# A change to a kernel

A Trainium2 kernel in raw Bass. Each change is traced through the code before it is run; then its result is given, and at the end why.

## The inputs

From the reference program:

~~~python
kernel_name = 'mk_perceiver_d1_seqx_r2_f1a7f1'
~~~

The reference program's inputs, by name, type and shape:

~~~text
x: float32 [2, 512, 512]
ctx_1024: float32 [2, 8192, 512]
_lenS2: int32 [2]
L0_xattn_W: float32 [512, 512]
L0_xattn_b: float32 [512]
L0_attn_W_attn: float32 [512, 1536]
L0_attn_W_proj: float32 [512, 512]
L0_ffn_norm_gamma: float32 [512]
L0_ffn_slot_norm_gamma: float32 [512]
L0_ffn_slot_embeds: float32 [8, 256, 512]
L0_ffn_w1: float32 [8, 512, 2048]
L0_ffn_b1: float32 [8, 2048]
L0_ffn_w2: float32 [8, 2048, 512]
L0_ffn_b2: float32 [8, 512]
~~~

## The kernel

This version passes the check below. Parts that the changes do not touch are left out, as marked.

~~~python
from contextlib import ExitStack
import concourse.bass as bass
from concourse import mybir
ALU = mybir.AluOpType
ACT = mybir.ActivationFunctionType
AX = mybir.AxisListType
F32 = mybir.dt.float32
F16 = mybir.dt.float16
BF16 = mybir.dt.bfloat16
I32 = mybir.dt.int32
P = 128
D = 512
DC = D // P
B = 2
NQ = 512
QT = NQ // P
T = B * QT
NK = 8192
KT = NK // P
CT = 4
KC = KT // CT
H = 16
HD = D // H
E = 8
ES = 256
M = E * ES
HID = 2048
HC = HID // 512
MC = M // 512
UP = 32.0
# ... lines 31 to 46 left out
N_CTX = B * 2 * KC
N_WO, N_WQ, N_WK, N_WV, N_WP = range(N_CTX, N_CTX + 5)
N_EXP = N_CTX + 5
GROUPS = B * MC
COMBINED = [[], []] + [[c] for c in range(MC)] + [[c, c + 1] for c in range(MC, GROUPS, 2)]
# ... lines 52 to 58 left out
def program(nc, x, ctx_stream, square_stream, expert_stream, lens, xattn_b, gamma, slot_gamma,
            slot_embeds, b1, b2, consts, out):
    with ExitStack() as ctx:
        def sb(name, shape, dt):
            return ctx.enter_context(nc.sbuf_tensor(name, shape, dt))
        def sem(name):
            return ctx.enter_context(nc.semaphore(name))
        def dram(name, shape, dt):
            return nc.dram_tensor(name, shape, dt, kind="Internal").ap()
        psum = ctx.enter_context(nc.psum_tensor("psum", [P, 8, 512], F32))
        S = sb("S", [P, KT, 512], F32)
        A = sb("A", [P, 16, 512], F32)
        raw = sb("raw", [P, 2, CT * 512], F32)
        whi = sb("whi", [P, 2, CT, 512], F16)
        wlo = sb("wlo", [P, 2, CT, 512], F16)
# ... lines 74 to 81 left out
        lens_i = sb("lens_i", [P, B], I32)
        lens_f = sb("lens_f", [P, B], F32)
# ... lines 84 to 88 left out
        one16 = sb("one16", [P, 2], F16)
# ... lines 90 to 94 left out
        table = sb("table", [P, B], F32)
# ... lines 96 to 101 left out
        row_part = sb("row_part", [P, MC, QT], F32)
        row_bias = sb("row_bias", [P, B, QT], F32)
        row_sum = sb("row_sum", [P, B, QT, MC], F32)
# ... lines 105 to 111 left out
        def view(buf, at, n, dt, *dims):
            v = buf[:, at:at + n, :].rearrange("p a b -> p (a b)")
            if dt != F32:
                v = v.bitcast(dt)
            names = "abc"[:len(dims)]
            if len(dims) > 1:
                v = v.rearrange(f"p ({' '.join(names)}) -> p {' '.join(names)}", **dict(zip(names, dims)))
            return v
        def flat(v):
            return v.rearrange("p a n -> p (a n)")
        NH = B * H
        qT = [view(A, 4 * i, 4, F16, DC, T * P) for i in range(2)]
        pp = [[view(A, 8 + 4 * u + 2 * i, 2, F16, CT, 512) for i in range(2)] for u in range(2)]
        x_nat = [view(S, 16, 4, F32, QT, 512), view(A, 12, 4, F32, QT, 512)]
        resid = view(S, 0, 8, F32, T, 512)
        tT = [view(S, 8 + 4 * i, 4, F16, DC, T * P) for i in range(2)]
        nat = view(S, 16, 8, F32, T, 512)
        q_stack = view(S, 24, 16, F16, B, H, NQ)
        k_stack = view(S, 40, 16, F16, B, H, NQ)
# ... lines 131 to 137 stand in the diff
        prob_t = [a_flat[:, (2 + u) * NB:(3 + u) * NB] for u in range(2)]
        prob_16 = [[a_flat[:, (4 + u) * NB:(5 + u) * NB].bitcast(F16)[:, i * NB:(i + 1) * NB]
                    for i in range(2)] for u in range(2)]
        xn_nat = [view(S, 24 + 4 * i, 4, F16, T, 512) for i in range(2)]
        snT = [view(S, 48 + 8 * i, 8, F16, DC, M) for i in range(2)]
        L = view(S, 32, 16, F32, MC, QT, 512)
        se_nat = [view(S, at, 8, F32, M // P // 2, 512) for at in (24, 40)]
        disp = view(A, 0, 4, F32, QT, 512)
        disp_16 = [[view(A, 4 + 4 * u + 2 * i, 2, F16, QT, 512) for i in range(2)] for u in range(2)]
        comb = view(A, 12, 4, F32, QT, 512)
        slots = view(S, 16, 4, F32, DC, 512)
        slots_16 = view(S, 20, 4, F16, 2, DC, 512)
        comb_16 = [whi[:, 0, :, :], wlo[:, 0, :, :]]
        e_slots = [view(S, 8 + 4 * u, 4, F16, 2, DC, 512) for u in range(2)]
        e_comb = [view(S, 16 + 4 * u, 4, F16, 2, 4, 512) for u in range(2)]
        hid = view(S, 24, 4, F32, CT, 512)
        hid_16 = [[view(S, 28 + 4 * u + 2 * i, 2, F16, CT, 512) for i in range(2)] for u in range(2)]
        eo = view(S, 56, 4, F32, 4, 512)
        eo_16 = [view(S, 44 + 2 * i, 2, F16, 4, 512) for i in range(2)]
        b2_rows = view(S, 48, 8, F32, E, 512)
        b1_cols = run_max[:, 0:E * HID // P]
        o_scratch = dram("o_scratch", [P, QT * 512], F32)
        slots_dram = dram("slots_dram", [E, P, 2, DC, B, ES], F16)
        comb_dram = dram("comb_dram", [E, P, 2, B, 2, NQ], F16)
# ... lines 162 to 166 left out
        x_loaded = [sem(f"x_loaded{b}") for b in range(B)]
# ... lines 168 to 174 left out
        rows_ready = sem("rows_ready")
# ... lines 176 to 187 left out
        tile_shifted = sem("tile_shifted")
# ... lines 189 to 243 left out
        e_slots_in = [sem(f"e_slots_in{u}") for u in range(2)]
        e_comb_in = [sem(f"e_comb_in{u}") for u in range(2)]
        hid_done = sem("hid_done")
# ... lines 247 to 252 stand in the diff
        comb_kept = sem("comb_kept")
        stored = sem("stored")
        block = ctx.enter_context(nc.Block())
        TURN_X, TURN_O, TURN_HN, TURN_Y = (range(T * i, T * (i + 1)) for i in range(4))
# ... lines 257 to 259 left out
        TURN_XN = [4 * T + late.index(("xn", t)) for t in range(T)]
        TURN_BANK = [n % 4 for n in range(5 * T)] + [2 + n % 2 for n in range(len(late) - T)]
        def beside(g):
            tiles = range(QT * (g + 1), QT * (g + 2))
            return ("sn", tiles) if g + 1 < MC else ("xn", range(QT, T)) if g + 1 == MC else ("", range(0))
        ROWS_X, ROWS_HN, ROWS_XN = 0, T, 2 * T
        SCORE_BANKS = [(0, [(0, 0), (2, P)]), (1, [(1, 0)]), (2, [(3, 0)])]
# ... lines 267 to 273 stand in the diff
            x_rows = x.rearrange("b (t p) d -> p (b t) d", p=P)
            def load(u, src):
                sp.dma_start(raw[:, u, :], src).then_inc(raw_loaded[u], 16)
# ... lines 277 to 286 left out
            sp.wait_ge(split_lo, N_WO - 1)
            load(N_WO % 2, square_stream[0])
            sp.wait_ge(p_lo, KC * (B - 1) + 2)
            sp.wait_ge(sum_kept, (KT + 1) * (B - 1) + 1 + 2 * CT)
# ... lines 291 to 294 left out
            sp.wait_ge(p_lo, KC * B - 1)
            sp.wait_ge(sum_kept, (KT + 1) * B - CT)
# ... lines 297 to 299 left out
            load(N_WQ % 2, square_stream[N_WQ - N_WO])
# ... lines 301 to 303 left out
            for n in (N_WK, N_WV, N_WP):
                sp.wait_ge(split_lo, n - 1)
                load(n % 2, square_stream[n - N_WO])
            for w, (stack, done, parts) in enumerate(((q_stack, q_stacked, (0, 0, 1, 1)),
                                                      (k_stack, k_stacked, (0, 1, 0, 1)))):
                sp.wait_ge(qkv_lo, T * (w + 1))
                if w:
                    sp.wait_ge(split_lo, N_EXP - 1)
# ... lines 312 to 321 stand in the diff
                sp.dma_start(se_nat[i], slot_embeds[half, :].rearrange("(t p) d -> p t d", p=P)).then_inc(se_loaded, 16)
            sp.wait_ge(split_lo, N_EXP)
            load((N_EXP + 1) % 2, expert_stream[1])
# ... lines 325 to 333 left out
            def store_combine(g):
                b, mc = divmod(g, MC)
                sp.wait_ge(comb_lo, 4 * (g + 1))
                for part in range(2):
                    sp.dma_start(comb_dram[2 * mc:2 * mc + 2, :, part, b, :, :].rearrange("e p m n -> p e (m n)"),
                                 comb_16[part].rearrange("p (e m) n -> p e (m n)", e=2)).then_inc(comb_moved, 16)
            def store_slots(g):
                b, mc = divmod(g, MC)
                sp.wait_ge(slot_lo, g + 1)
                for e in range(2 * mc, 2 * mc + 2):
                    for part in range(2):
                        sp.dma_start(slots_dram[e, :, part, :, b, :],
                                     slots_16[:, part, :, (e % 2) * ES:(e % 2 + 1) * ES]
                                     ).then_inc(slot_moved if e else first_moved, 16)
            for g in range(GROUPS):
# ... lines 349 to 354 left out
                if g == GROUPS - 2:
                    sp.wait_ge(first_moved, 32 * B)
                    sp.wait_ge(logit_mm, QT * GROUPS)
# ... lines 358 to 361 left out
            store_slots(GROUPS - 1)
            def expert_loads(e, u, first=False, last=False):
                for s in range(3 if first else 2, 8 if last else 10):
# ... lines 365 to 367 left out
                    if s == 3 and first:
                        sp.wait_ge(slot_moved, 64 * GROUPS - 32 * B)
                        sp.wait_ge(comb_moved, 32 * GROUPS)
# ... lines 371 to 373 left out
                    if s == 8:
                        if not first:
                            sp.wait_ge(comb_mm, T * e)
                        load_expert(e + 1, 1 - u, "comb")
            expert_loads(0, 0, first=True)
            with sp.Fori(0, E // 2 - 1) as i:
                expert_loads(2 * i + 1, 1)
                expert_loads(2 * i + 2, 0)
            expert_loads(E - 1, 1, last=True)
            out_rows = out.rearrange("b (t p) d -> p (b t) d", p=P)
            for t in range(T):
                sp.wait_ge(comb_kept, T * (E - 1) + t + 1)
# ... lines 386 to 388 left out
        def _(pool):
            for b in range(B):
# ... lines 391 to 401 left out
                if b == 0:
                    pool.wait_ge(o_ready, QT)
                    pool.dma_start(o_scratch, flat(S[:, KT - QT:KT, :])).then_inc(o_moved, 16)
            with pool.Fori(0, NH // 2) as i:
                for u in range(2):
                    pool.wait_ge(head_hi, 2 * i + u + 1)
                    nc.gpsimd.tensor_tensor(prob_16[u][1], prob_t[u], prob_16[u][0],
                                            ALU.subtract).then_inc(head_lo, 1)
# ... lines 410 to 414 left out
            for g in range(GROUPS):
                pool.wait_ge(slot_hi, g + 1)
                nc.gpsimd.tensor_tensor(slots_16[:, 1, :, :], slots, slots_16[:, 0, :, :],
                                        ALU.subtract).then_inc(slot_lo, 1)
        @block.scalar
        def _(act):
            def hi_part(pair, u):
# ... lines 422 to 425 left out
                nc.scalar.activation(flat(whi[:, u, :, :]), raw[:, u, :], ACT.Copy, scale=UP).then_inc(split_hi, 1)
# ... lines 427 to 432 left out
            def turn_hi(order, tiles, dst, scale):
                for t in tiles:
                    act.wait_ge(turned, order[t] + 1)
                    nc.scalar.activation(dst[:, :, t * P:(t + 1) * P],
                                         psum[:, TURN_BANK[order[t]], :].rearrange("p (c n) -> p c n", c=DC),
                                         ACT.Copy, scale=scale).then_inc(turned_hi, 1)
            square_root(0)
            hi_part(0, 0)
            turn_hi(TURN_X, range(0, QT), qT[0], UP)
            square_root(1)
            act.wait_ge(setup_done, 3)
            for b in range(B):
# ... lines 445 to 451 left out
                def probabilities(i, u):
# ... lines 453 to 455 left out
                    s = S[:, bass.ds(CT * j, CT), :]
# ... lines 457 to 461 left out
                    nc.scalar.activation(pp[u][0], s, ACT.Copy).then_inc(p_hi, 1)
                start += KC // 2
                nc.scalar.activation(table[:, b:b + 1], exp_up[:, 0:1], ACT.Exp)
                if b:
                    act.wait_ge(products, products_after(N_CTX // B - 1))
                for k in range(CT):
                    head_of = tile_shifted if k < CT - 1 else shifted
                    act.wait_ge(head_of, (CT - 1) * b + k + 1 if k < CT - 1 else KC * b + 1)
                    last = nc.scalar.activation(S[:, k, :], S[:, k, :], ACT.Exp, bias=exp_up[:, 0:1],
# ... lines 471 to 477 left out
                    nc.scalar.activation(pp[0][0][:, k, :], S[:, k, :], ACT.Copy).then_inc(
                        tile_hi if k < CT - 1 else p_hi, 1)
                hi_part(start, 1)
                if b == 0:
                    turn_hi(TURN_X, range(QT, T), qT[0], UP)
# ... lines 483 to 487 left out
                    probabilities(i, 1)
                    hi_part(i + 1, 0)
# ... lines 490 to 497 stand in the diff
                if len(dst.shape) == 3:
                    src = src.rearrange("p (h d) -> p h d", h=H)
                nc.scalar.activation(dst, src, ACT.Copy, scale=1.0 / UP).then_inc(qkv_hi, 1)
            for w, n in enumerate((N_WQ, N_WK)):
                for t in range(T):
# ... lines 503 to 509 stand in the diff
                b, k = divmod(t, QT)
                qkv_high(N_WV, t, v_nat[0][:, b * H:(b + 1) * H, k, :])
                if t == 0:
                    hi_part(N_WP // 2, N_WP % 2)
            def head_exponentials(g, u):
                for n, (bank, tiles) in enumerate(SCORE_BANKS):
# ... lines 516 to 518 left out
                    for q, at in tiles:
                        c, width = SCORE_COL[q], (q + 1) * P
                        last = nc.scalar.activation(
                            prob[u][:, PROB_AT[q]:PROB_AT[q] + width], psum[:, bank, at:at + width], ACT.Exp,
                            bias=head_bias[:, u, c:c + 1], scale=DOWN / HD ** 0.5,
                            accum_out=head_sum[:, u, q:q + 1])
                    last.then_inc(head_exp, 1)
            def head_high(g, u):
# ... lines 527 to 529 left out
                nc.scalar.activation(prob_16[u][0], prob_t[u], ACT.Copy).then_inc(head_hi, 1)
            act.wait_ge(q_stacked, STACKED)
            act.wait_ge(k_stacked, STACKED)
# ... lines 533 to 543 left out
            turn_hi(TURN_Y, range(T), tT[0], UP)
            hi_part(N_EXP // 2, N_EXP % 2)
            n_squares = [0]
            def squares(tiles, first):
                for n, rows in enumerate(tiles):
                    n_squares[0] += 1
                    nc.scalar.activation(bcast[:, :], rows, ACT.Square,
                                         accum_out=sq_sum[:, first + n:first + n + 1]).then_inc(squares_ready, 1)
                    act.wait_ge(squares_ready, n_squares[0])
                cols = slice(first, first + len(tiles))
# ... lines 554 to 560 left out
            def scale_slots(i):
                act.wait_ge(sn_factors, i + 1)
                for t in range(4 * i, 4 * i + 4):
                    rows = se_nat[t // 8][:, t % 8, :]
                    nc.scalar.activation(rows, rows, ACT.Copy, scale=sq_rec[:, T + t:T + t + 1]).then_inc(sn_scaled, 1)
# ... lines 566 to 572 left out
            turn_hi(TURN_SN, range(0, QT), snT[0], UP)
            scale_slots(2)
            turn_hi(TURN_XN, range(0, QT), tT[0], UP)
# ... lines 576 to 581 left out
            def disp_high(g):
# ... lines 583 to 587 left out
                nc.scalar.activation(disp_16[g % 2][0], disp, ACT.Copy).then_inc(disp_hi, 1)
# ... lines 589 to 598 left out
            def combine_high(g):
                if g:
                    act.wait_ge(comb_moved, 32 * g)
                for m in range(4):
                    act.wait_ge(comb_turned, 4 * g + m + 1)
                    nc.scalar.activation(comb_16[0][:, m, :], psum[:, 2 + m % 2, :], ACT.Copy).then_inc(comb_hi, 1)
            def slots_high(g):
                act.wait_ge(slot_kept, 4 * g + 4)
                if g:
                    act.wait_ge(first_moved, 32 * ((g - 1) // MC + 1))
                    act.wait_ge(slot_moved, 64 * g - 32 * ((g - 1) // MC + 1))
                nc.scalar.activation(slots_16[:, 0, :, :], slots, ACT.Copy).then_inc(slot_hi, 1)
            def keep_logits(g, rows):
                b, mc = divmod(g, MC)
                if b:
                    act.wait_ge(disp_shift, g - MC + 1)
                    act.wait_ge(comb_exp, g - MC + 1)
# ... lines 616 to 619 left out
            def tokens_high(b):
                for t in range(QT * b, QT * (b + 1)):
                    act.wait_ge(rows_ready, ROWS_XN + t + 1)
                    nc.scalar.activation(xn_nat[0][:, t, :], nat[:, t, :], ACT.Copy, scale=UP).then_inc(xn_hi, 1)
            for g in range(-2, GROUPS):
                combined = COMBINED[g] if g >= 0 else []
# ... lines 626 to 637 left out
                if g + 2 < GROUPS:
# ... lines 639 to 644 left out
                if 0 <= g + 1 < GROUPS:
                    disp_high(g + 1)
                for c in combined[:1]:
                    combine_high(c)
                for c in combined[1:]:
                    combine_exp(c)
                    combine_high(c)
            slots_high(GROUPS - 1)
            def chunk_high(e, s):
# ... lines 654 to 656 left out
                nc.scalar.activation(flat(whi[:, n % 2, :, :]), raw[:, n % 2, :], ACT.Copy, scale=UP).then_inc(split_hi, 1)
            def hidden(e, hc, s):
                q = HC * e + hc
                first = isinstance(q, int) and q == 0
                if not first:
# ... lines 662 to 668 left out
                nc.scalar.activation(hid_16[hc % 2][0], hid, ACT.Copy, scale=UP).then_inc(hid_hi, 1)
            def out_high(e):
                act.wait_ge(eo_kept, 4 * e + 4)
                if not (isinstance(e, int) and e == 0):
                    act.wait_ge(comb_mm, T * e)
                nc.scalar.activation(eo_16[0], eo, ACT.Copy).then_inc(eo_hi, 1)
            def expert(e, first=False, last=False):
                chunk_high(e, 2)
                if not first:
                    out_high(e - 1)
# ... lines 679 to 690 left out
            act.wait_ge(comb_moved, 32 * GROUPS)
            chunk_high(0, 1)
            act.wait_ge(bias_loaded, 32)
            hidden(0, 0, 0)
            expert(0, first=True)
# ... lines 696 to 702 stand in the diff
            def link(ins):
                steps[0] += 1
                ins.then_inc(dve_step, 1)
                dve.wait_ge(dve_step, steps[0])
            def lo_part(pair, u):
                dve.wait_ge(split_hi, 2 * pair + u + 1)
                nc.vector.scalar_tensor_tensor(flat(wlo[:, u, :, :]), raw[:, u, :], UP, flat(whi[:, u, :, :]),
                                               ALU.mult, ALU.subtract).then_inc(split_lo, 1)
# ... lines 711 to 715 left out
            def layernorm(dst, src, b, done):
# ... lines 717 to 726 left out
                for t in tiles:
                    nc.vector.tensor_scalar(dst[:, t % QT, :], src[:, t % QT, :], mean_var[:, t, 0:1], rstd[:, t:t + 1],
                                            ALU.subtract, ALU.mult).then_inc(done, 1)
            def turn_lo(order, tiles, dst, hi, scale):
                for t in tiles:
                    dve.wait_ge(turned_hi, order[t] + 1)
                    nc.vector.scalar_tensor_tensor(
                        dst[:, :, t * P:(t + 1) * P],
                        psum[:, TURN_BANK[order[t]], :].rearrange("p (c n) -> p c n", c=DC), scale,
                        hi[:, :, t * P:(t + 1) * P], ALU.mult, ALU.subtract).then_inc(turned_lo, 1)
# ... lines 737 to 739 left out
            def layernorm_x(b):
# ... lines 741 to 743 left out
                layernorm(x_nat[b], x_nat[b], b, rows_ready)
# ... lines 745 to 747 left out
            turn_lo(TURN_X, range(0, QT), qT[1], qT[0], UP)
# ... lines 749 to 753 left out
            for b in range(B):
                link(nc.vector.tensor_scalar(qneg[:, :], cst[:, C_QPOS:C_QPOS + NQ], lens_f[:, b:b + 1],
# ... lines 756 to 760 left out
                def keep_scores(i, u, k):
                    tile = CT * (2 * i + u - 2 * KC * b) + k
                    dve.wait_ge(products, 4 * (2 * i + u) + k + 1)
                    nc.vector.scalar_tensor_tensor(
                        flat(S[:, bass.ds(tile, 1), :]), qneg[:, :],
                        kmask[:, bass.ds(tile, 1)], psum[:, k, :], ALU.mult, ALU.add).then_inc(scores_kept, 1)
                def keep_maximum(i, u, k):
                    tile = CT * (2 * i + u - 2 * KC * b) + k
                    dve.wait_ge(scores_kept, KT * b + tile + 1)
                    dve.wait_ge(max_kept, (KT + 1) * b + tile + 1)
                    nc.vector.tensor_tensor(run_max[:, :], run_max[:, :], flat(S[:, bass.ds(tile, 1), :]),
                                            ALU.max).then_inc(max_kept, 1)
                nc.vector.memset(run_max[:, :], -3.0e38).then_inc(max_kept, 1)
                start = b * N_CTX // 4
                with dve.Fori(start, start + KC // 2) as i:
                    for u in range(2):
# ... lines 777 to 792 stand in the diff
                    if k < CT - 1:
                        dve.wait_ge(tile_hi, (CT - 1) * b + k + 1)
                    else:
                        dve.wait_ge(p_hi, KC * b + 1)
                    nc.vector.tensor_tensor(pp[0][1][:, k, :], S[:, k, :], pp[0][0][:, k, :],
                                            ALU.subtract).then_inc(tile_lo if k < CT - 1 else p_lo, 1)
                def shift(i, u):
                    s = S[:, bass.ds(CT * (2 * i + u - KC * (2 * b + 1)), CT), :]
                    nc.vector.tensor_tensor(s, s, bcast[:, :].unsqueeze(1).broadcast_to([P, CT, 512]),
                                            ALU.subtract).then_inc(shifted, 1)
                def p_low(i, u):
                    j = 2 * i + u - KC * (2 * b + 1)
                    dve.wait_ge(p_hi, KC * b + j + 1)
                    nc.vector.tensor_tensor(pp[u][1], S[:, bass.ds(CT * j, CT), :], pp[u][0],
                                            ALU.subtract).then_inc(p_lo, 1)
# ... lines 808 to 811 left out
                if b == 0:
                    turn_lo(TURN_X, range(QT, T), qT[1], qT[0], UP)
# ... lines 814 to 830 left out
                for q in range(QT):
                    nc.vector.tensor_scalar(S[:, KT - QT + q, :], psum[:, 4 + q, :], rcol[:, q:q + 1], 1.0 / UP,
                                            ALU.mult, ALU.mult).then_inc(o_ready, 1)
            turn_lo(TURN_O, range(T), tT[1], tT[0], UP)
# ... lines 835 to 838 left out
            def keep_projection(n, tiles):
                for t in tiles:
                    dve.wait_ge(products, products_after(n - 1) + t + 1)
                    nc.vector.scalar_tensor_tensor(resid[:, t, :], psum[:, 4 + t % 4, :], DOWN, resid[:, t, :],
                                                   ALU.mult, ALU.add).then_inc(proj_kept, 1)
                    dve.wait_ge(proj_kept, (T if n == N_WP else 0) + t + 1)
                    b = t // QT
# ... lines 846 to 855 stand in the diff
                if len(dst.shape) == 3:
                    src = src.rearrange("p (h d) -> p h d", h=H)
                nc.vector.scalar_tensor_tensor(dst, src, 1.0 / UP, hi, ALU.mult, ALU.subtract).then_inc(qkv_lo, 1)
            for w, n in enumerate((N_WQ, N_WK)):
                for t in range(T):
# ... lines 861 to 867 stand in the diff
                b, k = divmod(t, QT)
                qkv_low(2, t, *(v_nat[i][:, b * H:(b + 1) * H, k, :] for i in (1, 0)))
# ... lines 870 to 879 left out
            def head_negate(g, u, n):
# ... lines 881 to 883 left out
                nc.vector.tensor_scalar(head_bias[:, u, cols], head_max[:, u, cols], -DOWN / HD ** 0.5, EXP_UP,
# ... lines 885 to 892 left out
            def head_keep(g, u):
                dve.wait_ge(head_rec_ready, g + 1)
                dve.wait_ge(head_y, g + 1)
                nc.vector.scalar_tensor_tensor(
                    y_nat[:, :, bass.ds(g, 1), :].rearrange("p q a d -> p (q a) d"),
                    psum[:, 6 + u, 0:QT * HD].rearrange("p (q d) -> p q d", q=QT), 1.0 / UP,
                    head_rec[:, u, :].unsqueeze(2).broadcast_to([P, QT, HD]), ALU.mult, ALU.mult).then_inc(head_kept, 1)
# ... lines 900 to 943 left out
            def rms_tokens(b):
                tiles = range(QT * b, QT * (b + 1))
                link(rms_factors(slice(QT * b, QT * (b + 1))))
                for t in tiles:
                    nc.vector.scalar_tensor_tensor(nat[:, t, :], nat[:, t, :], sq_rec[:, t:t + 1],
                                                   run_max[:, :], ALU.mult, ALU.mult).then_inc(rows_ready, 1)
# ... lines 950 to 962 left out
            keep_projection(N_WP, range(T - 1, T))
            turn_lo(TURN_XN, range(0, QT), tT[1], tT[0], UP)
            layernorm_residual(1, z_ready)
            rms_tokens(1)
            def turn_lo_beside(kind, tiles):
                if kind == "sn":
                    turn_lo(TURN_SN, tiles, snT[1], snT[0], UP)
                elif kind == "xn":
                    turn_lo(TURN_XN, tiles, tT[1], tT[0], UP)
            def disp_low(g):
                dve.wait_ge(disp_hi, g + 1)
                nc.vector.tensor_tensor(disp_16[g % 2][1], disp, disp_16[g % 2][0], ALU.subtract).then_inc(disp_lo, 1)
            def tokens_low(b):
                for t in range(QT * b, QT * (b + 1)):
                    dve.wait_ge(xn_hi, t + 1)
                    nc.vector.scalar_tensor_tensor(xn_nat[1][:, t, :], nat[:, t, :], UP, xn_nat[0][:, t, :],
                                                   ALU.mult, ALU.subtract).then_inc(xn_lo, 1)
            def disp_maxima(g):
                mc = g % MC
                nc.vector.tensor_reduce(bcast[:, :], L[:, mc, :, :].rearrange("p q n -> p n q"),
                                        AX.X, ALU.max).then_inc(cmax_ready, 1)
                if g + 1 < GROUPS:
# ... lines 985 to 989 left out
            def row_maxima(g):
                b, mc = divmod(g, MC)
                dve.wait_ge(logit_kept, QT * (g + 1))
                link(nc.vector.tensor_reduce(row_part[:, mc, :], L[:, mc, :, :], AX.X, ALU.max))
                if mc == MC - 1:
# ... lines 995 to 998 left out
            def disp_subtract(g):
                mc = g % MC
# ... lines 1001 to 1003 left out
                nc.vector.tensor_tensor(disp, L[:, mc, :, :],
                                        psum[:, 5, :].unsqueeze(1).broadcast_to([P, QT, 512]),
                                        ALU.subtract).then_inc(disp_shift, 1)
# ... lines 1007 to 1018 left out
            def combine_low(g):
                for m in range(4):
                    dve.wait_ge(comb_hi, 4 * g + m + 1)
                    nc.vector.tensor_tensor(comb_16[1][:, m, :], psum[:, 2 + m % 2, :], comb_16[0][:, m, :],
                                            ALU.subtract).then_inc(comb_lo, 1)
            turn_lo_beside(*beside(0))
            slot_factors(3)
            for g in range(-1, GROUPS):
                if g + 1 < GROUPS:
                    dve.wait_ge(logit_kept, QT * (g + 2))
                    disp_maxima(g + 1)
# ... lines 1030 to 1036 stand in the diff
                    continue
                disp_sums(g)
                keep_slots(g, 0)
# ... lines 1040 to 1042 left out
                keep_slots(g, 2)
                if g + 1 < GROUPS:
                    disp_low(g + 1)
# ... lines 1046 to 1052 stand in the diff
            dve.wait_ge(comb_exp, GROUPS)
            link(nc.vector.tensor_reduce(row_rec[:, :], row_sum[:, :, :, :].rearrange("p b q m -> p (b q) m"),
                                         AX.X, ALU.add))
            link(nc.vector.reciprocal(row_rec[:, :], row_rec[:, :]))
            link(nc.vector.tensor_scalar(row_rec[:, :], row_rec[:, :], 1.0 / UP, None, ALU.mult))
            def chunk_low(e, s):
                n = N_EXP + s
                dve.wait_ge(split_hi, 8 * e + n + 1)
                nc.vector.scalar_tensor_tensor(flat(wlo[:, n % 2, :, :]), raw[:, n % 2, :], UP,
                                               flat(whi[:, n % 2, :, :]), ALU.mult, ALU.subtract).then_inc(split_lo, 1)
            def hidden_low(e, hc):
                dve.wait_ge(hid_hi, HC * e + hc + 1)
                nc.vector.scalar_tensor_tensor(hid_16[hc % 2][1], hid, UP, hid_16[hc % 2][0],
                                               ALU.mult, ALU.subtract).then_inc(hid_lo, 1)
            def keep_out(e):
                for r in range(4):
                    dve.wait_ge(products, products_after(N_EXP - 1) + 4 * (8 * e + (8 if not isinstance(e, int) or e < E - 1 else 7) + 1))
                    nc.vector.scalar_tensor_tensor(eo[:, r, :], psum[:, 4 + r, :], 1.0 / UP,
                                                   flat(b2_rows[:, bass.ds(e, 1), :]), ALU.mult, ALU.add).then_inc(eo_kept, 1)
            def out_low(e):
                dve.wait_ge(eo_hi, e + 1)
                nc.vector.tensor_tensor(eo_16[1], eo, eo_16[0], ALU.subtract).then_inc(eo_lo, 1)
            def keep_combined(e):
                for t in range(T):
                    dve.wait_ge(comb_mm, T * e + t + 1)
                    nc.vector.scalar_tensor_tensor(resid[:, t, :], psum[:, t % 4, :], row_rec[:, t:t + 1],
                                                   resid[:, t, :], ALU.mult, ALU.add).then_inc(comb_kept, 1)
            def expert(e, first=False, last=False):
                if not first:
                    keep_out(e - 1)
                chunk_low(e, 2)
                if not first:
                    out_low(e - 1)
                hidden_low(e, 1)
                chunk_low(e, 3)
                if not first:
# ... lines 1089 to 1102 left out
            link(nc.vector.tensor_scalar(b2_rows, b2_rows, UP, None, ALU.mult))
            expert(0, first=True)
            with dve.Fori(1, E - 1) as e:
# ... lines 1106 to 1112 stand in the diff
            def product(out_, lhs, rhs, start, stop):
                nc.tensor.matmul(out_, lhs[0], rhs[0], start=start, stop=False)
                nc.tensor.matmul(out_, lhs[0], rhs[1], start=False, stop=False)
                return nc.tensor.matmul(out_, lhs[1], rhs[0], start=False, stop=stop)
            def turn(order, tiles, src):
                for t in tiles:
# ... lines 1119 to 1121 left out
                    elif order in (TURN_X, TURN_HN, TURN_XN):
                        first = {id(TURN_X): ROWS_X, id(TURN_HN): ROWS_HN, id(TURN_XN): ROWS_XN}[id(order)]
                        pe.wait_ge(rows_ready, first + t + 1)
# ... lines 1125 to 1127 left out
                    for c in range(DC):
# ... lines 1129 to 1136 left out
            for b in range(B):
                def scores(i, u):
                    j = 2 * i + u - 2 * KC * b
                    pe.wait_ge(split_lo, 2 * i + u + 1)
                    for k in range(CT):
# ... lines 1142 to 1145 left out
                        for c in range(DC):
                            last = product(psum[:, k, :], [x_[:, c, k * P:(k + 1) * P] for x_ in w[u]],
                                           [x_[:, c, b * NQ:(b + 1) * NQ] for x_ in qT], c == 0, c == DC - 1)
# ... lines 1149 to 1157 left out
                    last = nc.tensor.transpose(psum[:, 0, q * P:(q + 1) * P], run_max[:, q * P:(q + 1) * P], ident)
                last.then_inc(stat_mm, 1)
                pe.wait_ge(stat_dve, b + 1)
# ... lines 1161 to 1167 stand in the diff
                    pe.wait_ge(split_lo, 2 * i + u + 1)
                    pe.wait_ge(p_lo, KC * b + j + 1)
                    for q in range(QT):
                        for k in range(CT):
                            done = product(psum[:, 4 + q, :], [x_[:, k, q * P:(q + 1) * P] for x_ in pp[u]],
                                           [x_[:, k, :] for x_ in w[u]], False, last and k == CT - 1)
                        done.then_inc(products, 1)
                def first_values(i):
                    pe.wait_ge(split_lo, 2 * i + 1)
                    for k in range(CT):
# ... lines 1178 to 1181 left out
                        for q in range(QT):
                            done = product(psum[:, 4 + q, :], [x_[:, k, q * P:(q + 1) * P] for x_ in pp[0]],
                                           [x_[:, k, :] for x_ in w[0]], k == 0, False)
                        done.then_inc(products, 1)
# ... lines 1186 to 1197 left out
                for q in range(QT):
                    done = nc.tensor.matmul(psum[:, CT - 1, 2 * q:2 * q + 2], run_sum[:, q * P:(q + 1) * P], ones[:, 0:2],
                                            start=True, stop=True)
                done.then_inc(stat_mm, 1)
            def project(n, order, tiles):
                pe.wait_ge(split_lo, n + 1)
                for t in tiles:
                    pe.wait_ge(turned_lo, order[t] + 1)
                    if t >= 4:
                        pe.wait_ge(proj_kept, (T if n == N_WP else 0) + t - 3)
                    for c in range(DC):
                        last = product(psum[:, 4 + t % 4, :], [x_[:, c, t * P:(t + 1) * P] for x_ in tT],
                                       [x_[:, c, :] for x_ in w[n % 2]], c == 0, c == DC - 1)
                    last.then_inc(products, 1)
            pe.wait_ge(o_loaded, 16)
# ... lines 1213 to 1220 stand in the diff
                pe.wait_ge(split_lo, n + 1)
                for t in range(T):
                    if T * k + t >= 4:
                        pe.wait_ge(qkv_lo, T * k + t - 3)
                    b, f = divmod(t, DC)
                    if n == N_WQ and t == QT:
                        turn(TURN_HN, range(QT, T), rows_of(nat))
                        pe.wait_ge(turned_lo, TURN_HN[T - 1] + 1)
                    for c in range(DC):
                        if n == N_WV:
                            lhs = [x_[:, c, t * P:(t + 1) * P] for x_ in tT]
                            rhs = [x_[:, c, :] for x_ in w[n % 2]]
                        else:
                            lhs = [x_[:, c, f * P:(f + 1) * P] for x_ in w[n % 2]]
                            rhs = [x_[:, c, b * NQ:(b + 1) * NQ] for x_ in tT]
                        last = product(psum[:, 4 + t % 4, :], lhs, rhs, c == 0, c == DC - 1)
                    last.then_inc(products, 1)
            q_heads, k_heads = (s_.rearrange("p b h n -> p (b h n)") for s_ in (q_stack, k_stack))
            def score_head(g, u):
                for n, (bank, tiles) in enumerate(SCORE_BANKS):
                    if not (isinstance(g, int) and g == 0):
                        pe.wait_ge(head_exp, 3 * (g - 1) + n + 1)
                    for q, at in tiles:
                        width = (q + 1) * P
                        nc.tensor.matmul(psum[:, bank, at:at + width], q_heads[:, bass.ds(NQ * g + q * P, P)],
                                         k_heads[:, bass.ds(NQ * g, width)], start=True, stop=False)
# ... lines 1247 to 1261 left out
            def head_out(g, u):
# ... lines 1263 to 1265 left out
                for q in range(QT):
                    for k in range(q + 1):
                        at = BLOCK_AT[k] + (q - k) * P
                        last = product(psum[:, 6 + u, q * HD:(q + 1) * HD],
                                       [x_[:, at:at + P] for x_ in prob_16[u]],
                                       [x_[:, bass.ds(QT * HD * g + k * HD, HD)] for x_ in v_heads], k == 0, k == q)
                last.then_inc(head_y, 1)
            pe.wait_ge(q_stacked, STACKED)
            pe.wait_ge(k_stacked, STACKED)
# ... lines 1275 to 1316 left out
            def logits(g, rows):
                b, mc = divmod(g, MC)
                pe.wait_ge(turned_lo, max(TURN_SN[QT * mc + QT - 1] if b == 0 else 0, TURN_XN[QT * b + QT - 1]) + 1)
                for q in rows:
                    if QT * g + q >= 2:
                        pe.wait_ge(logit_kept, QT * g + q - 1)
                    for c in range(DC):
                        at = (QT * b + q) * P
                        last = product(psum[:, q % 2, :], [x_[:, c, at:at + P] for x_ in tT],
                                       [x_[:, c, mc * 512:(mc + 1) * 512] for x_ in snT], c == 0, c == DC - 1)
                    last.then_inc(logit_mm, 1)
            def dispatch_sums(g):
                pe.wait_ge(disp_lo, g + 1)
                for m in range(4):
                    for q in range(QT):
                        for part in range(2):
                            last = nc.tensor.matmul(psum[:, 4, 2 * m:2 * m + 2],
                                                    disp_16[g % 2][part][:, q, m * P:(m + 1) * P], one16[:, :],
                                                    start=q + part == 0, stop=q + part == QT)
                last.then_inc(sum_mm, 1)
            def spread_sums(g):
                pe.wait_ge(sum_diag, g + 1)
                if g + 1 < GROUPS:
# ... lines 1340 to 1342 left out
            def slot_products(g, c):
                b = g // MC
# ... lines 1345 to 1360 left out
            for g in range(-2, GROUPS):
                if g + 2 < GROUPS:
# ... lines 1363 to 1367 left out
                if 0 <= g + 1 < GROUPS:
                    turn_maxima(g + 1)
                if g + 2 < GROUPS:
                    logits(g + 2, range(2, QT))
                if 0 <= g + 1 < GROUPS:
# ... lines 1373 to 1375 left out
                pe.wait_ge(xn_lo, QT * (g // MC + 1))
# ... lines 1377 to 1381 left out
                    turn_combine(c)
                slot_products(g, 2)
# ... lines 1384 to 1394 stand in the diff
                        last = product(psum[:, k, :], [x_[:, c, k * P:(k + 1) * P] for x_ in w[n % 2]],
                                       [e_slots[u][:, i, c, :] for i in range(2)], c == 0, c == DC - 1)
                    last.then_inc(products, 1)
            def second_products(e, hc, s):
                q = HC * e + hc
# ... lines 1400 to 1402 left out
                for k in range(CT):
                    for r in range(4):
                        last = product(psum[:, 4 + r, :], [x_[:, k, r * P:(r + 1) * P] for x_ in hid_16[hc % 2]],
# ... lines 1406 to 1416 stand in the diff
                        last = product(psum[:, t % 4, :],
                                       [e_comb[u][:, i, 2 * b + m, q * P:(q + 1) * P] for i in range(2)],
                                       [x_[:, 2 * b + m, :] for x_ in eo_16], m == 0, m == 1)
                    last.then_inc(comb_mm, 1)
            def expert(e, u, nth, first=False, last=False):
                first_products(e, 1, 1, u)
                if not first:
                    pe.wait_ge(eo_kept, 4 * e)
                second_products(e, 0, 2)
# ... lines 1426 to 1433 stand in the diff
                if not last:
                    pe.wait_ge(e_slots_in[1 - u], 16 * (nth + (1 if u == 1 else 0)))
                    first_products(e + 1, 0, -1 , 1 - u)
# ... lines 1437 to 1440 left out
            pe.wait_ge(comb_lo, 4 * GROUPS)
            first_products(0, 0, 0, 0)
            pe.wait_ge(slot_kept, 4 * GROUPS)
            expert(0, 0, 1, first=True)
            with pe.Fori(0, E // 2 - 1) as i:
                expert(2 * i + 1, 1, i + 1)
# ... lines 1447 to 1453 stand in the diff
    from concourse.bass_utils import run_bass_kernel_spmd
    a = {k: np.asarray(v) for k, v in inputs.items()}
# ... lines 1456 to 1459 left out
    for b in range(B):
        turned = ctx[b].T
        for j in range(KC):
            part = slice(512 * j, 512 * (j + 1))
            ctx_stream[2 * KC * b + j] = cut(turned[:, part], 512)
            ctx_stream[2 * KC * b + KC + j] = cut(ctx[b, part, :], 512)
    w_attn = a["L0_attn_W_attn"]
    square_stream = np.stack([cut(a["L0_xattn_W"].T, 512)]
# ... lines 1468 to 1470 left out
    def first(e, hc):
        return cut(w1[e][:, 512 * hc:512 * (hc + 1)], 512)
    def second(e, hc):
        return cut(w2[e][512 * hc:512 * (hc + 1), :], 512)
    order = [first(0, 0)]
    for e in range(E):
        for hc in range(1, HC):
            order += [first(e, hc), second(e, hc - 1)]
        if e + 1 < E:
            order.append(first(e + 1, 0))
        order.append(second(e, HC - 1))
    expert_stream = np.stack(order)
# ... lines 1483 to 1486 left out
    consts[0, :, C_QPOS:C_QPOS + NQ] = np.arange(NQ)
# ... lines 1488 to 1498 left out
    arrays = {
# ... lines 1500 to 1502 left out
        "b1": np.ascontiguousarray(a["L0_ffn_b1"].reshape(E * HID // P, P).T), "b2": a["L0_ffn_b2"],
# ... lines 1504 to 1513 left out
~~~

## The check

Each version is built for the chip and then run in the instruction-level simulator with its race detector on. The run must end, and the outputs must be finite and agree with the reference within bounds. A version can fail by a data race, a semaphore race, a deadlock, NaN or inf, wrong values, a read of memory that it has not written, or a refusal by the build. The simulator fills memory that was never written with NaN and refuses most reads of bytes that still belong to an earlier tile. The race detector takes semaphore waits and drains, with what follows from them, as order. Queue order serves between TensorE's matmuls and transposes, except in the row-tile case below; on another engine it does not order a compute instruction's write after an earlier compute instruction's read, whatever the distance. It also counts as data races, when nothing orders them, two engines on one PSUM bank and 32-partition quadrant, reads included; two matmuls from different row tiles of one tiling mode into one bank and quadrant; and two Pool instructions in which different Q7 cores both read or both write the same 16 partitions, the cores being counted from each operand's start partition. A wait on an engine's compute instruction covers its earlier compute instructions. Most reads of SBUF or PSUM bytes last written under another tensor's name are refused, padding included.

## Change 1, to the kernel above

~~~diff
--- before.py
+++ after.py
@@ -131,7 +131,7 @@
         o_nat = view(S, 56, 8, F32, T, 512)
         v_nat = [view(S, 56 + 4 * i, 4, F16, NH, QT, HD) for i in range(2)]
         y_nat = view(S, 16, 8, F32, QT, NH, HD)
-        qk = [[view(A, 8 * w + 4 * i, 4, F16, QT, T * P) for i in range(2)] for w in range(2)]
+        qk = [[view(A, 8 * w + 4 * i, 4, F16, B, DC, NQ) for i in range(2)] for w in range(2)]
         a_flat = flat(A[:, :, :])
         NB = QT * (QT + 1) // 2 * P
         prob = [a_flat[:, u * NB:(u + 1) * NB] for u in range(2)]
@@ -247,6 +247,8 @@
         hid_hi = sem("hid_hi")
         hid_lo = sem("hid_lo")
         eo_kept = sem("eo_kept")
+        eo_half_hi = sem("eo_half_hi")
+        eo_half_lo = sem("eo_half_lo")
         eo_hi = sem("eo_hi")
         eo_lo = sem("eo_lo")
         comb_mm = sem("comb_mm")
@@ -267,7 +269,7 @@
         SCORE_COL = {q: n for n, q in enumerate([0, 2, 1, 3])}
         TURN_BANKS = [(3, [(0, 0)]), (4, [(1, 0), (3, 3 * P)]), (5, [(2, 0)])]
         PROB_AT = {q: q * (q + 1) // 2 * P for q in range(QT)}
-        STACKED = 16 * B * (P // HD) ** 2
+        STACKED = 16 * (P // HD) ** 2
         N_CHUNKS = N_EXP + 2 * E * HC
         @block.sync
         def _(sp):
@@ -312,10 +314,9 @@
                     load(N_EXP % 2, expert_stream[0])
                 for j in range(P // HD):
                     for g, part in enumerate(parts):
-                        for b in range(B):
-                            sp.dma_start(stack[HD * g:HD * (g + 1), b, j::P // HD, :],
-                                         qk[w][part][HD * j:HD * (j + 1), :, b * NQ:(b + 1) * NQ]
-                                         ).then_inc(done, 16)
+                        sp.dma_start(stack[HD * g:HD * (g + 1), :, j::P // HD, :],
+                                     qk[w][part][HD * j:HD * (j + 1), :, :, :]
+                                     ).then_inc(done, 16)
             sp.wait_ge(head_scores, len(SCORE_BANKS) * H)
             for i in range(2):
                 half = slice(M // 2 * i, M // 2 * (i + 1))
@@ -490,8 +491,8 @@
             turn_hi(TURN_O, range(T), tT[0], UP)
             hi_part(N_WQ // 2, N_WQ % 2)
             square_root(0)
+            turn_hi(TURN_HN, range(0, QT), tT[0], UP)
             square_root(1)
-            turn_hi(TURN_HN, range(0, QT), tT[0], UP)
             def qkv_high(n, t, dst):
                 act.wait_ge(products, products_after(n - 1) + t + 1)
                 src = psum[:, 4 + t % 4, :]
@@ -503,7 +504,7 @@
                     b, f = divmod(t, DC)
                     if n == N_WQ and t == QT:
                         turn_hi(TURN_HN, range(QT, T), tT[0], UP)
-                    qkv_high(n, t, qk[w][0][:, f, b * NQ:(b + 1) * NQ])
+                    qkv_high(n, t, qk[w][0][:, b, f, :])
                     if t == 0:
                         hi_part((n + 1) // 2, (n + 1) % 2)
             for t in range(T):
@@ -696,7 +697,11 @@
             with act.Fori(1, E - 1) as e:
                 expert(e)
             expert(E - 1, last=True)
-            out_high(E - 1)
+            act.wait_ge(eo_kept, 4 * E - 2)
+            act.wait_ge(comb_mm, T * (E - 1))
+            nc.scalar.activation(eo_16[0][:, 0:2, :], eo[:, 0:2, :], ACT.Copy).then_inc(eo_half_hi, 1)
+            act.wait_ge(eo_kept, 4 * E)
+            nc.scalar.activation(eo_16[0][:, 2:4, :], eo[:, 2:4, :], ACT.Copy).then_inc(eo_hi, 1)
         @block.vector
         def _(dve):
             steps = [0]
@@ -777,16 +782,17 @@
                         keep_scores(i, u, 0)
                         lo_part(i + u, 1 - u)
                         for k in range(1, CT):
+                            keep_maximum(i, u, k - 1)
                             keep_scores(i, u, k)
-                            keep_maximum(i, u, k - 1)
                         keep_maximum(i, u, CT - 1)
                 dve.wait_ge(stat_mm, 3 * b + 1)
                 link(nc.vector.tensor_reduce(col[:, :], psum[:, 0, :].rearrange("p (a n) -> p a n", a=QT),
                                              AX.X, ALU.max))
                 diagonals().then_inc(stat_dve, 1)
                 dve.wait_ge(stat_mm, 3 * b + 2)
+                nc.vector.tensor_tensor(S[:, 0, :], S[:, 0, :], psum[:, 1, :], ALU.subtract).then_inc(tile_shifted, 1)
                 link(nc.vector.tensor_copy(bcast[:, :], psum[:, 1, :]))
-                for k in range(CT):
+                for k in range(1, CT):
                     nc.vector.tensor_tensor(S[:, k, :], S[:, k, :], bcast[:, :], ALU.subtract).then_inc(
                         tile_shifted if k < CT - 1 else shifted, 1)
                 for k in range(CT):
@@ -846,10 +852,12 @@
                     statistics(resid[:, QT * b:QT * (b + 1), :], t)
             def layernorm_residual(b, done):
                 layernorm(*(rows[:, QT * b:QT * (b + 1), :] for rows in (nat, resid)), b, done)
-            for b in range(B):
-                keep_projection(N_WO, range(QT * b, QT * (b + 1)))
-                layernorm_residual(b, rows_ready)
+            keep_projection(N_WO, range(0, QT))
+            layernorm_residual(0, rows_ready)
+            keep_projection(N_WO, range(QT, T - 1))
             turn_lo(TURN_HN, range(0, QT), tT[1], tT[0], UP)
+            keep_projection(N_WO, range(T - 1, T))
+            layernorm_residual(1, rows_ready)
             def qkv_low(w, t, dst, hi):
                 dve.wait_ge(qkv_hi, T * w + t + 1)
                 src = psum[:, 4 + t % 4, :]
@@ -861,7 +869,7 @@
                     b, f = divmod(t, DC)
                     if n == N_WQ and t == QT:
                         turn_lo(TURN_HN, range(QT, T), tT[1], tT[0], UP)
-                    qkv_low(w, t, *(qk[w][i][:, f, b * NQ:(b + 1) * NQ] for i in (1, 0)))
+                    qkv_low(w, t, *(qk[w][i][:, b, f, :] for i in (1, 0)))
                     if t == 0:
                         lo_part((n + 1) // 2, (n + 1) % 2)
             for t in range(T):
@@ -1030,7 +1038,7 @@
                     if g == 0:
                         disp_low(0)
                         tokens_low(0)
-                    if (g + 1) % MC < MC - 1:
+                    if (g + 1) % MC < MC - 1 or g + 1 == GROUPS - 1:
                         row_maxima(g + 1)
                     disp_subtract(g + 1)
                 if g < 0:
@@ -1046,7 +1054,7 @@
                 if g == 0:
                     tokens_low(1)
                 keep_slots(g, 3)
-                if (g + 2) % MC == MC - 1:
+                if (g + 2) % MC == MC - 1 and g + 2 < GROUPS - 1:
                     row_maxima(g + 2)
                 for c in COMBINED[g][1:]:
                     combine_low(c)
@@ -1106,7 +1114,12 @@
                 expert(e)
             expert(E - 1, last=True)
             keep_out(E - 1)
-            out_low(E - 1)
+            dve.wait_ge(eo_half_hi, 1)
+            nc.vector.tensor_tensor(eo_16[1][:, 0:2, :], eo[:, 0:2, :], eo_16[0][:, 0:2, :],
+                                    ALU.subtract).then_inc(eo_half_lo, 1)
+            dve.wait_ge(eo_hi, E)
+            nc.vector.tensor_tensor(eo_16[1][:, 2:4, :], eo[:, 2:4, :], eo_16[0][:, 2:4, :],
+                                    ALU.subtract).then_inc(eo_lo, 1)
             keep_combined(E - 1)
         @block.tensor
         def _(pe):
@@ -1161,7 +1174,7 @@
                 nc.tensor.matmul(psum[:, 1, :], ones, diag[:, :, :].rearrange("p a n -> p (a n)"),
                                  start=True, stop=True).then_inc(stat_mm, 1)
                 if b == 0:
-                    pe.wait_ge(tile_shifted, 1)
+                    pe.wait_ge(tile_shifted, 2)
                     turn(TURN_X, range(QT, T), lambda t, c: x_nat[1][:, t - QT, c * P:(c + 1) * P])
                 def values(i, u, last=False):
                     j = 2 * i + u - KC * (2 * b + 1)
@@ -1213,8 +1226,9 @@
             turn(TURN_O, range(0, CT - 1), rows_of(o_nat))
             pe.wait_ge(o_ready, T)
             turn(TURN_O, range(CT - 1, T), rows_of(o_nat))
-            project(N_WO, TURN_O, range(T))
+            project(N_WO, TURN_O, range(0, T - 1))
             turn(TURN_HN, range(0, QT), rows_of(nat))
+            project(N_WO, TURN_O, range(T - 1, T))
             pe.wait_ge(turned_lo, TURN_HN[QT - 1] + 1)
             pe.wait_ge(proj_kept, T)
             for k, n in enumerate((N_WQ, N_WK, N_WV)):
@@ -1384,11 +1398,13 @@
                 slot_products(g, 3)
                 for c in COMBINED[g][1:]:
                     turn_combine(c)
-            def first_products(e, hc, s, u):
+            def first_products(e, hc, s, u, combined=False):
                 q = HC * e + hc
                 n = N_EXP + s
                 pe.wait_ge(split_lo, 8 * e + n + 1)
                 for k in range(CT):
+                    if combined:
+                        pe.wait_ge(comb_kept, T * (e - 1) + QT + k + 1)
                     if not (isinstance(q, int) and q == 0):
                         pe.wait_ge(hid_done, CT * (q - 1) + k + 1)
                     for c in range(DC):
@@ -1406,11 +1422,14 @@
                                        [x_[:, k, :] for x_ in w[n % 2]],
                                        hc == 0 and k == 0, hc == HC - 1 and k == CT - 1)
                     last.then_inc(products, 1)
-            def combine(e, u, nth):
+            def combine(e, u, nth, last=False):
                 pe.wait_ge(e_comb_in[u], 16 * nth)
-                pe.wait_ge(eo_lo, e + 1)
+                if not last:
+                    pe.wait_ge(eo_lo, e + 1)
                 for t in range(T):
                     b, q = divmod(t, QT)
+                    if last and q == 0:
+                        pe.wait_ge(*((eo_lo, E) if b else (eo_half_lo, 1)))
                     if t >= 4:
                         pe.wait_ge(comb_kept, T * e + t - 3)
                     for m in range(2):
@@ -1426,8 +1445,7 @@
                 if not first:
                     pe.wait_ge(hid_done, CT * (HC * e + 1) + CT)
                     combine(e - 1, 1 - u, nth - (1 if u == 0 else 0))
-                    pe.wait_ge(comb_kept, T * e)
-                first_products(e, 2, 3, u)
+                first_products(e, 2, 3, u, combined=not first)
                 second_products(e, 1, 4)
                 first_products(e, 3, 5, u)
                 second_products(e, 2, 6)
@@ -1447,7 +1465,7 @@
                 expert(2 * i + 2, 0, i + 2)
             expert(E - 1, 1, E // 2, last=True)
             pe.wait_ge(hid_done, CT * HC * E)
-            combine(E - 1, 1, E // 2)
+            combine(E - 1, 1, E // 2, last=True)
 def kernel(**inputs):
     import numpy as np
     import concourse.bacc as bacc
~~~

### Trace

1. Hunks, in diff order.
 - `qk` becomes `[P, B, DC, NQ]` F16 over the same blocks of A.
 - New semaphores `eo_half_hi` and `eo_half_lo`.
 - `STACKED` loses the factor B, and the stacking DMAs take both batches at once.
 - ACT runs `turn_hi(TURN_HN, 0..3)` before `square_root(1)`; `qkv_high`/`qkv_low` index `[:, b, f, :]`.
 - ACT and DVE split the last expert's `eo_16` into two halves.
 - DVE runs `keep_maximum(k-1)` before `keep_scores(k)`.
 - The shift of S tile 0 reads PSUM bank 1 directly, and the PE wait on `tile_shifted` goes from 1 to 2.
 - DVE and PE move projection tile 7 behind the first TURN_HN turns.
 - `row_maxima(7)` moves from g=5 to g=6.
 - `first_products` takes per-bank `comb_kept` waits; `combine` takes `last`.

2. `qk` shapes. Four blocks of A are 4*512*4 = 8192 bytes, or 4096 F16, and B*DC*NQ = 2*4*512 = 4096. The DMA destination `stack[HD*g:HD*(g+1), :, j::4, :]` is [32, 2, 4, 512], and the source `qk[w][part][HD*j:HD*(j+1), :, :, :]` is [32, 2, 4, 512]. Head 4f+j of batch b receives `[b, f]`, the same pairing as the removed lines. On the destination, h steps 2048 elements four times and b steps 8192, so the two dims merge. Partitions stay in dim 0, as the Trainium skill's SBUF page requires.

3. The stacking count. j has 4 values and g has 4, which gives 16 DMAs per stack at 16 each, or 256. `STACKED = 16 * 4 ** 2` is 256, the complete total, so the wait covers every DMA. The writers use `[:, b, f, :]`, a 2-D [P, 512] operand, so the `len(dst.shape) == 3` branch stays off. The eight (b, f) writes fill the view, and `qkv_lo >= T*(w+1)` precedes the DMAs.

4. Projection reorder: is there a cycle?
 - PE projects tiles 0..6, turns HN 0..3, then projects tile 7.
 - Tiles 4..6 wait for `proj_kept` 1..3, and tile 7 for 4. DVE gives 0..3 first, then `layernorm_residual(0)`, which needs ACT `square_root(0)`. That call stands before the moved `turn_hi`.
 - `rows_ready` then reaches 12, and the turns need 9..12.
 - DVE keeps 4..6, whose products are already issued, then runs `turn_lo`, which waits for ACT's `turn_hi`, which waits only for the turns.
 - DVE keeps 7, which PE issues with no wait on that `turn_lo`. Its statistics feed `square_root(1)`, now after `turn_hi`.
 Every wait points to earlier work, so there is no cycle. The order of increments on `turned`, `turned_hi`, `products` and `proj_kept` is unchanged.

5. Projection reorder: buffers and banks. Could `turn_hi(TURN_HN, 0..3)` overwrite `tT` columns that the projection still reads? It writes columns 0..511. Tiles 0..3 read these before the HN turns on the PE queue, and ACT waits on the turns. Tile 7, possibly concurrent, reads columns 896..1023, which are disjoint. HN turns use orders 16..19, banks 0..3; tile 7 uses bank 7, freed by `proj_kept` 4. Those banks last held TURN_O 12..15, whose `turned_lo` projections up to tile 6 cover only through order 14. Order 15's release depends on the wait in left-out lines 1125-1127, which guard bank reuse in `turn`. Order 19 is the turn that reuses bank 3. That wait is unseen, but it sits inside `turn` itself. Before the change, tile 7's wait supplied the same order. This is a residual doubt.

6. More on that doubt. ACT and DVE process order 15 without needing anything from later PE work. ACT's `square_root(0)` and DVE's `keep_projection` both come after their own whole TURN_O loops: DVE runs `turn_lo(TURN_O, range(T), ...)` before `keep_projection(N_WO, ...)`. HN turns wait for `rows_ready` 9, incremented by DVE in `layernorm_residual(0)`, and a wait on an engine's compute instruction covers its earlier compute instructions. So order 15's bank reads are finished before any HN turn, which closes the doubt without the hidden lines. After tile 7, `pe.wait_ge(proj_kept, T)` still frees banks 4..7 for the qkv products.

7. Maximum swap. For k=1 the order is `keep_maximum(0)`, which waits `scores_kept >= KT*b+tile+1` from the preceding `keep_scores(0)`, then `keep_scores(1)`. `max_kept` needs (KT+1)*b+tile+1: the memset gives the first, each maximum the next. `keep_maximum(3)` closes each trip, so totals are unchanged.

8. Direct shift. After `stat_mm >= 3b+2`, DVE subtracts bank 1 from S tile 0 with one PSUM input, which is legal on VectorE. S tile 0 was completed by `scores_kept`, and its maximum by the `max_kept` chain behind the statistics. `link(tensor_copy(bcast, bank 1))` follows. Could the PE turn write bank 1 during that copy? `tile_shifted` 1 is now the direct shift, while 2 is tile 1, issued after `link` waited for the copy. PE waits for 2, so the copy is over. Tiles 0, 1, 2 give three increments and tile 3 gives `shifted`, matching ACT's waits (CT-1)*b+k+1. At b=1 the printed PE work after this uses banks 4..7, then bank 3.

9. `row_maxima` with MC=4, GROUPS=8. Start-of-trip calls now cover 0, 1, 2, 4, 5, 6 and 7; end-of-trip covers 3 at g=1. Each group is called once, and batch 1 runs 4, 5, 6, 7 in order. The first user of batch 1's `row_bias` is combine 4, at `COMBINED[6]`. At g=6 DVE has passed `logit_kept >= 32` and `disp_maxima(7)`, whose `if g + 1 < GROUPS` part is skipped, and then calls `row_maxima(7)`. It precedes `disp_subtract(7)` and everything ACT does for `disp_high(7)`. g=5 uses only combine 3, of batch 0. The body of `combine_exp` is left out; nothing printed makes `row_maxima(7)` depend on combine 4.

10. Expert overlap. `combine(e-1)` tile 4+k uses bank k. Its keep is increment T*(e-1)+4+k+1, exactly the wait before `first_products(e, 2, ...)` writes bank k. At e=1 that is 5..8, at e=4 it is 29..32, and at e=7 it is 53..56. The `split_lo` wait now comes first; DVE issues `chunk_low(e, 3)` before the following block, with no need of the delayed PE work. e=0 passes `combined=False`.

11. The last expert. `keep_out(7)` takes `eo_kept` 29..32. ACT waits for 30, so rows 0 and 1 are complete, and for `comb_mm` 56, so expert 6 no longer reads `eo_16`. DVE writes the low half after `eo_half_hi`, and rows 2:4 after `eo_hi` 8. Both full counters end at 8. PE tiles 0..3 read rows 0 and 1 after `eo_half_lo` 1; tiles 4..7 read rows 2 and 3 after `eo_lo` 8. Tile 4 then also waits `comb_kept` 57, which DVE gives after its second half. Banks 0..3 are free by `hid_done` CT*HC*E. Concurrent writes touch other rows of `eo` and `eo_16`.

12. Weighing: no step ends in a fault. The riskiest new access is the HN turn into bank 3 before projection tile 7, closed by `pe.wait_ge(rows_ready, first + t + 1)` behind DVE's full `turn_lo(TURN_O, range(T), ...)`. The left-out `combine_exp` and layernorm lines leave a small remainder. The forecast is a pass.

Verdict before the run: it passes the check (chance of passing: 88 in 100).

### Result

The version deadlocked.

~~~text
DeadlockException: Deadlock detected!
simulate(): machine quiescent with 6 timeline(s) still parked — deadlock:
  Core 0: DVE waits for PE, PE waits for DVE.
  The program has branches, so an instruction said to be still to come may never run.
  Core 0: DVE is stuck at I-3760 (TensorScalarPtr, kernel.py:1086): comb_mm (Sem196) is 4 and must be >= 5. PE I-8520 (Matmult, kernel.py:1129) adds 1 on each pass of its loop, and PE is stuck in that loop at I-10183; 31 more instructions would add to it.
  Core 0: PE is stuck at I-10183 (FusedRegOps, just before kernel.py:1127): eo_lo (Sem195) is 1 and must be >= 8. DVE I-3730 (TensorTensor, kernel.py:1082) adds 1 on each pass of its loop, and DVE is stuck in that loop at I-3760; 2 more instructions would add to it.
  Core 0: PL is stuck at I-10010 (EventSemaphore, just after kernel.py:418): barrier_Pool_Activation_PE_DVE_SP_gather (Sem96) is 0 and must be >= 4. SP I-10007 (Drain, just after kernel.py:387) would add 1, but comes 56 instructions after I-10021, where SP is stuck; 3 more instructions would add to it.
  Core 0: SP is stuck at I-10021 (FusedRegOps, just before kernel.py:278): split_lo (Sem103) is 81 and must be >= 82. DVE I-3728 (TensorScalarPtr, kernel.py:1069) adds 1 on each pass of its loop, and DVE is stuck in that loop at I-3760; 13 more instructions would add to it.
  ... the rest is left out
~~~

## Trying a fix

The cut message has PE needing `eo_lo >= 8` at 1, while DVE needs `comb_mm >= 5` at 4. So PE is inside `combine(0, ...)`, called by expert 1 without `last`. There `last` starts False, but change 1 gave that name to the new parameter while the loop still assigns `last = product(...)`. After tile 0 it holds a matmul instruction, which counts as true. At t = 4, q is 0 and b is 1, so PE waits for `eo_lo >= E`, the wait of the last expert. Only `out_low(0)` has run, and DVE cannot go on without tile 4. A repair must keep the flag unchanged through the loop. Renaming the loop's result does so in two lines, leaving waits and callers alone. `first_products` avoids the slip by calling its flag `combined`; `values` by assigning `done`.

~~~diff
--- before.py
+++ after.py
@@ -1434,8 +1434,8 @@
                         pe.wait_ge(comb_kept, T * e + t - 3)
                     for m in range(2):
-                        last = product(psum[:, t % 4, :],
+                        done = product(psum[:, t % 4, :],
                                        [e_comb[u][:, i, 2 * b + m, q * P:(q + 1) * P] for i in range(2)],
                                        [x_[:, 2 * b + m, :] for x_ in eo_16], m == 0, m == 1)
-                    last.then_inc(comb_mm, 1)
+                    done.then_inc(comb_mm, 1)
             def expert(e, u, nth, first=False, last=False):
                 first_products(e, 1, 1, u)
~~~

With `last` left alone, experts 0 to 6 wait only for `eo_lo >= e + 1`, and the final call waits for `eo_half_lo` 1 at tile 0 and `eo_lo` 8 at tile 4. No count or buffer changes, and `comb_mm` still rises once a tile. The remaining risk is a fault the deadlock hid in later experts: the per-bank `comb_kept` waits or the split halves of `eo_16`. Their printed counts agree, so a pass is likely. Chance of passing: 93 in 100.

The patched version passed the check.

The run confirms the cause and the cure: `last` keeps the caller's value, every wait that change 1 meant to add stays, only the stray wait for `eo_lo >= E` in the middle calls goes, and no overlap is given up. The patched version was not run on a chip. The hunks passed together; none is proven alone. In the forecast, "wait only for `eo_lo >= e + 1`" holds of `eo_lo` alone: `combine` also has `pe.wait_ge(e_comb_in[u], 16 * nth)`, and waits on `comb_kept` from tile 4.

## Why change 1 failed

The deciding rule is Python's name binding, in the code: a parameter is a local name, and an assignment in the body replaces its value for every later read in that call, later trips of a loop included. Before the change `combine` had no parameter of that name and did its one `eo_lo` wait ahead of the loop, so the rebinding was harmless.

A chip would very likely hang too (not run): the waits are emitted into the program, and the Trainium skill's page on debugging hangs names unsatisfiable semaphore waits as a cause.

The trace in hindsight. Step 11 stopped short. It ran `combine` only for the last expert, where the wait for the full `eo_lo` at t=4 is intended. What it says of that call agrees with the code, but the run never got there, and its "Both full counters end at 8" did not come true: `eo_lo` stopped at 1. No step ran `combine(e - 1, 1 - u, ...)` with the default `last=False`. Step 10 covered the overlap after the middle combines and took their tiles 4 to 7 as issued, without tracing the changed body. It was assumed that `last` keeps the caller's value for the whole loop.

The printed lines showed otherwise. The hunk has `def combine(e, u, nth, last=False)` and `if last and q == 0`, and the same loop has `last = product(psum[:, t % 4, :],` and `last.then_inc(comb_mm, 1)`. Running t=0 to t=4 of `combine(0, ...)` by hand would have shown the extra wait.

The `comb_kept` counts of step 10 hold on recount. Step 12's claim that no step ends in a fault rests on that gap, and its forecast of a pass was wrong.

To carry over. When a change adds a parameter to a function, search the body for an assignment to the same name that runs before a later read of the parameter, in the next trip of a loop too. If the parameter is a flag, trace the call with it off past the first trip, as well as the call with it on.
